# A change to a kernel

A Trainium2 kernel in raw Bass. Each change is traced through the code before it is run; then its result is given, and at the end why.

## The inputs

From the reference program:

~~~python
kernel_name = 'mk_seq_preln_d1_jaxref_r2_7df2fe'
_drawn_inputs = setup_inputs
def setup_inputs(seed: int=0):
    np.random.seed(seed)
    _w = jnp.asarray
    def _L0_attn_setup():
        import jax, jax.numpy as jnp
        import numpy as np
        from jax import lax
        N_EMBD = 512
        N_HEAD = 16
        HEAD_DIM = N_EMBD // N_HEAD
        EPS = 1e-06
        B, T = (4, 1024)
        def _feature_map(x):
            return jax.nn.elu(x) + 1.0
        key = jax.random.key(seed)
        ks = jax.random.split(key, 5)
        scale = 1.0 / np.sqrt(N_EMBD)
        return {'x': jax.random.normal(ks[0], (B, T, N_EMBD), jnp.float32), 'W_attn': jax.random.normal(ks[1], (N_EMBD, 3 * N_EMBD), jnp.float32) * scale, 'b_attn': jax.random.normal(ks[2], (3 * N_EMBD,), jnp.float32) * 0.01, 'W_proj': jax.random.normal(ks[3], (N_EMBD, N_EMBD), jnp.float32) * scale, 'b_proj': jax.random.normal(ks[4], (N_EMBD,), jnp.float32) * 0.01}
    _L0_attn_in = _L0_attn_setup()
    def _L0_ffn_setup():
        import jax, jax.numpy as jnp
        import numpy as np
        FP8_MAX = 448.0
        SCALE = 1.0
        _FP8_DTYPE = getattr(jnp, 'float8_e4m3fn', jnp.float16)
        def quantize_e4m3(t, scale):
            return jnp.clip(t / scale, -FP8_MAX, FP8_MAX).astype(_FP8_DTYPE)
        key = jax.random.key(seed)
        kx, kw = jax.random.split(key)
        B, N, C, F = (8, 2048, 512, 512)
        x = jax.random.normal(kx, (B, N, C), dtype=jnp.float32)
        weight = jax.random.normal(kw, (F, C), dtype=jnp.float32) * 0.02
        bias = jnp.zeros((F,), dtype=jnp.float32)
        return {'x': x, 'weight': weight, 'bias': bias}
    _L0_ffn_in = _L0_ffn_setup()
    _d = {'L0_attn_x': _L0_attn_in['x'], 'L0_attn_W_attn': _L0_attn_in['W_attn'], 'L0_attn_b_attn': _L0_attn_in['b_attn'], 'L0_attn_W_proj': _L0_attn_in['W_proj'], 'L0_attn_b_proj': _L0_attn_in['b_proj'], 'L0_ffn_weight': _L0_ffn_in['weight'], 'L0_ffn_bias': _L0_ffn_in['bias']}
    _x0 = _d['L0_attn_x']
    _d['L0_attn_x'] = jax.random.normal(jax.random.fold_in(jax.random.key(seed), 1), (8, 1024, 512), dtype=_x0.dtype)
    del _x0
    return _d
def setup_inputs(seed=0):
    import zlib
    import numpy as np
    out = dict(_drawn_inputs(seed))
    spreads = {'L0_ffn_bias': (0.0, 0.1)}
    factors = {'L0_attn_b_attn': 4.521, 'L0_attn_b_proj': 4.684}
    for name, (base, spread) in spreads.items():
        noise = np.random.default_rng([zlib.crc32(name.encode()), seed]).standard_normal(out[name].shape)
        drawn = base * np.exp(spread * noise) if base else spread * noise
        out[name] = jnp.asarray(drawn.astype(out[name].dtype))
    for name, factor in factors.items():
        out[name] = (out[name] * factor).astype(out[name].dtype)
    return out
~~~

## The kernel

This version passes the check below. Parts that the changes do not touch are left out, as marked.

~~~python
from contextlib import ExitStack
import concourse.bass as bass
from concourse import mybir
ALU = mybir.AluOpType
ACT = mybir.ActivationFunctionType
AX = mybir.AxisListType
F32 = mybir.dt.float32
F32R = mybir.dt.float32r
F16 = mybir.dt.float16
BF16 = mybir.dt.bfloat16
F8 = mybir.dt.float8e4
I32 = mybir.dt.int32
D = 512
B = 8
T = 1024
P = 128
NT = B * T // P
NB = NT // 4
PER = T // P
LN_EPS = 1e-5
DEN_EPS = 1e-6
NX = 14
NR = 3
ORDER = (0, 4, 1, 5, 2, 6, 3, 7, 8, 9, 10, 11)
ORDER_0 = (0, 1, 2, 3, 4, 5, 6, 7, 8, 9, 10, 11)
FEATURES = (0, 4, 1, 5, 2, 6, 3, 7)
FEATURES_0 = (0, 1, 2, 3, 4, 5, 6, 7)
XB_ORDER = (*(m for n in range(8) for m in (n + 8, n)), *range(16, NT))
def qkv_count(j, i):
    return 12 * j + (ORDER if j else ORDER_0).index(i) + 1
def phi_count(j, i):
    return 8 * j + (FEATURES if j else FEATURES_0).index(i) + 1
def xb_count(m):
    return XB_ORDER.index(m) + 1
def state_count(n):
    return n + 1 - (n + 1) // PER
def tail(n):
    return n >= NT - 4
def dve_heads(n):
    return 3 if tail(n) else 1
def masked_dve(n, h):
    return n + 1 if not tail(n) else NT - 4 + 3 * (n - NT + 4) + h + 1
def masked_act(n, h):
    return 3 * n + h if not tail(n) else 3 * (NT - 4) + n - NT + 5
class Engine:
    def __init__(self, e):
        self.e = e
        self.seen = {}
    def wait_ge(self, sem, value):
        if self.seen.get(sem.name, 0) < value:
            self.e.wait_ge(sem, value)
            self.seen[sem.name] = value
def build(nc, x_d, wa_d, ba_d, wp_d, bp_d, wf_d, bf_d, out_d):
    ctx = ExitStack()
    with ctx:
        def sb(name, shape, dt):
            return ctx.enter_context(nc.sbuf_tensor(name, shape, dt))
        def psum(name):
            return ctx.enter_context(nc.psum_tensor(name, [P, 512], F32))
        def sem(name):
            return ctx.enter_context(nc.semaphore(f"s_{name}"))
        xs = sb("xs", [P, NX, D], F32)
        xn = sb("xn", [P, 2, D], F32)
        xnhl = sb("xnhl", [P, 4, 2, D], F16)
        xt = sb("xt", [P, 8, D], F16)
        qkv = [sb(f"qkv{i}", [P, 12, D], F32) for i in range(2)]
        ktok = sb("ktok", [P, 2, D], F32)
        rel = sb("rel", [P, 2, D], F32)
        sm = sb("sm", [P, 4, D], F32)
        state = sb("state", [P, 2, D], F32)
        cum = sb("cum", [P, 4, D], F32)
        carry = sb("carry", [P, 4], F32)
        rden = [sb(f"rden{i}", [P, 4, D], F32) for i in range(2)]
        y = sb("y", [P, D], F32)
        yh = sb("yh", [P, 2, D], F16)
        yl = sb("yl", [P, 2, D], F16)
# ... lines 77 to 86 left out
        causal = sb("causal", [P, P], BF16)
        pick = sb("pick", [P, 8, 4], F32)
        lend = sb("lend", [P, 4, P], BF16)
        part = sb("part", [P, 2, 16], F32)
        less = sb("less", [P, 4], F32)
        ident = sb("ident", [P, P], F32)
# ... lines 93 to 95 left out
        bf = sb("bf", [P, D], F32)
        half = sb("half", [P, 1], F32)
        st1 = sb("st1", [P, 4, 12], F32)
        st2 = sb("st2", [P, 4, 12], F32)
        wm = sb("wm", [P, 36], F32)
        R = [psum(f"R{i}") for i in range(NR)]
        S = [psum(f"S{i}") for i in range(4)]
        Y = psum("Y")
        xth, xtl = xt[:, 0:4, :], xt[:, 4:8, :]
        UN = [wm[:, 7 * i + 4:7 * i + 5] for i in range(4)]
        UP = [wm[:, 7 * i + 5:7 * i + 6] for i in range(4)]
        UN_V, UN_P = wm[:, 33:34], wm[:, 34:35]
        raw = qkv[1][:, :, :].rearrange("p a n -> p (a n)").rearrange("p (k n) -> p k n", k=4)
        raw_p = xs[:, NX - 4:NX, :]
# ... lines 110 to 117 left out
        s_wf, s_wp, s_bqk, s_bva, s_bias = sem("wf"), sem("wp"), sem("bqk"), sem("bva"), sem("bias")
# ... lines 119 to 121 left out
        s_t1, s_qkv, s_den, s_lent, s_score = sem("t1"), sem("qkv"), sem("den"), sem("lent"), sem("score")
        s_ktr, s_delta, s_av, s_proj = sem("ktr"), sem("delta"), sem("av"), sem("proj")
        s_ffn, s_t2, s_most = sem("ffn"), sem("t2"), sem("most")
        s_xth, s_wh, s_relu, s_whi = sem("xth"), sem("wh"), sem("relu"), sem("whi")
        s_xhi, s_ktok, s_dene = sem("xhi"), sem("ktok"), sem("dene")
        s_top16, s_mid16, s_rden = sem("top16"), sem("mid16"), sem("rden")
        s_scopy, s_wph, s_x28, s_x2b = sem("scopy"), sem("wph"), sem("x28"), sem("x2b")
        s_yh, s_o16 = sem("yh"), sem("o16")
        s_bn1, s_var1, s_bn2, s_var2 = sem("bn1"), sem("var1"), sem("bn2"), sem("var2")
        s_peak, s_all, s_range, s_up = sem("peak"), sem("all"), sem("range"), sem("up")
        s_xtl = sem("xtl")
        s_wl, s_wfd, s_phi, s_vs, s_bv = sem("wl"), sem("wfd"), sem("phi"), sem("vs"), sem("bv")
        s_xlo, s_v, s_scan, s_carry = sem("xlo"), sem("v"), sem("scan"), sem("carry")
        s_wpl, s_dinv, s_rest, s_third, s_less = sem("wpl"), sem("dinv"), sem("rest"), sem("third"), sem("less")
        s_smd, s_state, s_y, s_x1, s_res = sem("smd"), sem("state"), sem("y"), sem("x1"), sem("res")
        s_ident, s_causal, s_pick, s_zeros, s_half = sem("ident"), sem("causal"), sem("pick"), sem("zeros"), sem("half")
        s_rs1, s_xn, s_rs2, s_x2, s_xb, s_x1b = sem("rs1"), sem("xn"), sem("rs2"), sem("x2"), sem("xb"), sem("x1b")
        s_qc = sem("qc")
        s_sel, s_yl, s_lend, s_part = sem("sel"), sem("yl"), sem("lend"), sem("part")
        bank = {}
        def four(t):
            return t.rearrange("p (g m) -> p g m", g=4)
        def over(t):
            return t.unsqueeze(1).broadcast_to([P, 4, P])
        def inverse(j):
            a = rden[j % 2]
            b = a[:, 3, :].bitcast(BF16)
            return a[:, 0, :], b[:, 0:D], b[:, D:2 * D]
        def parts(n):
            j, c = divmod(n, 4)
            return qkv[j % 2], j, c, slice(c * P, (c + 1) * P)
        block = ctx.enter_context(nc.Block())
        @block.tensor
        def _(e):
            pe = Engine(e)
            ring = {"n": 0, "free": [None] * NR}
            def take(key, freed, value):
                r = ring["n"] % NR
                ring["n"] += 1
                if ring["free"][r]:
                    pe.wait_ge(*ring["free"][r])
                ring["free"][r] = (freed, value)
                bank[key] = R[r]
                return R[r]
            def matmul(out, a, b, start, stop):
                return e.matmul(out, a, b, start=start, stop=stop, skip_group_check=True)
            def transposes(out, ins):
                for i, a in enumerate(ins):
                    last = e.transpose(out[:, i * P:(i + 1) * P], a, ident[:, :])
                return last
            def t1(m):
                out = take(("t1", m), s_xtl, m + 1)
                pe.wait_ge(s_ident, 2)
                pe.wait_ge(s_xn, m + 1)
                transposes(out, [xn[:, m % 2, k * P:(k + 1) * P] for k in range(4)]).then_inc(s_t1, 1)
            def most(i):
                out = take(("most", i), s_all, i + 1)
                pe.wait_ge(s_ident, 2)
                pe.wait_ge(s_peak, i + 1)
                matmul(out[:, 0:P], wm[:, 7 * i:7 * i + 1].broadcast_to([P, P]), ident[:, :], True, True).then_inc(s_most, 1)
            def proj_qkv(j, i):
# ... lines 183 to 205 left out
                for m, (a, b) in enumerate(mms):
# ... lines 207 to 210 left out
                    mm = matmul(out[:, :], a, b, m == 0, m == 11)
                mm.then_inc(s_qkv, 1)
            def den(j):
                out = take(("den", j), s_dene, j + 1)
                pe.wait_ge(s_pick, 5)
                pe.wait_ge(s_qc, 4 * j + 4)
                for g in range(4):
                    mm = matmul(out[32 * g:32 * g + 32, :], pick[:, :, :].rearrange("p s h -> p (s h)"), cum[:, g, :],
                                True, True)
                mm.then_inc(s_den, 1)
            def lend_out(j, groups):
                for g in groups:
                    out = take(("lent", 4 * j + g), s_rden, 4 * j + g + 1)
                    pe.wait_ge(s_lend, 4)
                    pe.wait_ge(s_third, j + 1)
                    matmul(out[:, :], lend[:, g, :], inverse(j)[2], True, True).then_inc(s_lent, 1)
            def k_tokens(n):
                src, j, c, cols = parts(n)
                if n % PER == PER - 1:
                    return
                if n >= 2:
                    pe.wait_ge(s_y, n - 1)
                for g in range(4):
                    pe.wait_ge(s_phi, phi_count(j, 4 + g))
                transposes(Y, [src[:, 4 + g, cols] for g in range(4)]).then_inc(s_ktr, 1)
            def scores(n):
                src, j, c, cols = parts(n)
                for g in range(4):
                    pe.wait_ge(s_phi, phi_count(j, g))
                    pe.wait_ge(s_phi, phi_count(j, 4 + g))
                    for h in range(4):
                        rows = slice(32 * h, 32 * h + 32)
                        if n and g == 0:
                            if h < dve_heads(n - 1):
                                pe.wait_ge(s_smd, masked_dve(n - 1, h))
                            else:
                                pe.wait_ge(s_scopy, masked_act(n - 1, h))
                        mm = e.matmul(S[h][:, g * P:(g + 1) * P], src[rows, 4 + g, cols], src[rows, g, cols],
                                      start=True, stop=True)
                        if g == 3:
                            mm.then_inc(s_score, 1)
            def update(n):
                src, j, c, cols = parts(n)
                if n % PER == PER - 1:
                    return
                out = take(("delta", n), s_state, state_count(n))
                pe.wait_ge(s_ktok, state_count(n))
                pe.wait_ge(s_v, n + 1)
                for g in range(4):
                    for h in range(4):
                        at = (4 * g + h) * 32
                        mm = matmul(out[32 * h:32 * h + 32, 32 * g:32 * g + 32], ktok[:, n % 2, at:at + 32],
                                    src[:, 8 + c, at:at + 32], True, True)
                mm.then_inc(s_delta, 1)
            def values(n):
                src, j, c, cols = parts(n)
                first = n % PER == 0
                if n:
                    pe.wait_ge(s_y, n)
                if n + 1 < NT and (n + 1) % PER != PER - 1:
                    pe.wait_ge(s_ktok, state_count(n + 1))
                if not first:
                    pe.wait_ge(s_state, state_count(n - 1))
                    for g in range(4):
                        matmul(Y[:, g * P:(g + 1) * P], state[:, n % 2, g * P:(g + 1) * P], src[:, g, cols],
                               g == 0, False)
                pe.wait_ge(s_v, n + 1)
                for g in range(4):
                    for h in range(4):
                        if h < dve_heads(n):
                            pe.wait_ge(s_smd, masked_dve(n, h))
                        else:
                            pe.wait_ge(s_sel, masked_act(n, h))
                        col = (4 * g + h) * 32
                        mm = matmul(Y[32 * h:32 * h + 32, g * P:(g + 1) * P], src[:, 8 + c, col:col + 32],
                                    sm[:, h, g * P:(g + 1) * P], first and g == 0, True)
                mm.then_inc(s_av, 1)
            def proj(n):
                out = take(("proj", n), s_x1, n + 1)
                pe.wait_ge(s_wpl, 1)
                pe.wait_ge(s_yh, n + 1)
                for i, (b, g) in enumerate([(b, g) for b in (wph, wpl) for g in range(4)]):
                    matmul(out[:, :], yh[:, n % 2, g * P:(g + 1) * P], b[:, g, :], i == 0, False)
                pe.wait_ge(s_yl, n + 1)
                for g in range(4):
                    mm = matmul(out[:, :], yl[:, n % 2, g * P:(g + 1) * P], wph[:, g, :], False, g == 3)
                mm.then_inc(s_proj, 1)
            def t2(n):
                if n >= NT - 2:
                    out = take(("t2", n), s_x28, n + 1)
                    pe.wait_ge(s_x2, n + 1)
                    transposes(out, [x2[:, n % 2, k * P:(k + 1) * P] for k in range(4)]).then_inc(s_t2, 1)
            def ffn(n):
# ... lines 304 to 309 left out
                for k in range(4):
                    mm = matmul(out[:, :], x2t[:, n % 2, k, :], wft[:, k, :], k == 0, k == 3)
                mm.then_inc(s_ffn, 1)
            def ahead(j, s):
                if j < NB:
                    proj_qkv(j, ORDER[s])
                    if s == 10:
                        den(j)
# ... lines 318 to 355 left out
        def _(e):
            act = Engine(e)
            def copy(out, in_, **more):
                return e.activation(out, in_, ACT.Copy, **more)
# ... lines 360 to 374 left out
            def attn_weight(i):
                cols = slice(i * 256, (i + 1) * 256)
                act.wait_ge(s_up, i // 2 + 1)
                copy(wh[:, :, cols], raw[:, :, cols], scale=UP[i // 2]).then_inc(s_wh, 1)
            def proj_weight():
                act.wait_ge(s_up, 4)
                copy(wph[:, :, :], raw_p, scale=UP[3]).then_inc(s_wph, 1)
            def ffn_half():
                act.wait_ge(s_wfd, 1)
                copy(w_hi, w_f, scale=0.5, saturate=False).then_inc(s_whi, 1)
            def ln1_parts(m):
                act.wait_ge(s_xn, m + 1)
                if m >= 8:
                    act.wait_ge(s_xt[m % 4], 16 * (m // 4 - 1))
                copy(xnhl[:, m % 4, 0, :], xn[:, m % 2, :]).then_inc(s_xhi, 1)
            def den(j):
                act.wait_ge(s_den, j + 1)
                if j >= 2:
                    act.wait_ge(s_y, 4 * j - 4)
                elif j:
                    act.wait_ge(s_wft, 64)
                copy(inverse(j)[0], bank["den", j][:, :], bias=DEN_EPS).then_inc(s_dene, 1)
            def den_top(j):
                act.wait_ge(s_dinv, j + 1)
                copy(inverse(j)[1], inverse(j)[0]).then_inc(s_top16, 1)
            def den_middle(j):
                act.wait_ge(s_rest, j + 1)
                copy(inverse(j)[1], inverse(j)[0]).then_inc(s_mid16, 1)
            def lend_out(j, groups):
                for g in groups:
                    act.wait_ge(s_lent, 4 * j + g + 1)
                    copy(rden[j % 2][:, g, :], bank["lent", 4 * j + g][:, :]).then_inc(s_rden, 1)
            def k_tokens(n):
                if n % PER == PER - 1:
                    return
                act.wait_ge(s_ktr, state_count(n))
                if n >= 2 and (n - 2) % PER != PER - 1:
                    act.wait_ge(s_delta, state_count(n - 2))
                copy(ktok[:, n % 2, :], Y[:, :]).then_inc(s_ktok, 1)
            def scores(n):
                for h in range(dve_heads(n), 4):
                    act.wait_ge(s_score, 4 * n + h + 1)
                    if n:
                        act.wait_ge(s_av, n)
                    else:
                        act.wait_ge(s_qkv, 12)
                    copy(sm[:, h, :], S[h][:, :]).then_inc(s_scopy, 1)
            def t2(n):
                i = n % 2
                if n >= NT - 2:
                    act.wait_ge(s_t2, n - NT + 3)
                    act.wait_ge(s_x2b, n)
                    copy(x28[:, :], bank["t2", n][:, :], saturate=False).then_inc(s_x28, 1)
                    act.wait_ge(s_x28, n + 1)
                    act.wait_ge(s_ffn, n - 1)
                    copy(x2t[:, i, :, :], four(x28[:, :])).then_inc(s_x2b, 1)
                    return
                act.wait_ge(s_x2, n + 1)
                if n:
                    act.wait_ge(s_x2b, n)
                copy(x28[:, :], x2[:, i, :], saturate=False).then_inc(s_x28, 1)
                act.wait_ge(s_x28, n + 1)
                if n >= 2:
                    act.wait_ge(s_x2t[i], 16 * (n // 2))
                copy(x2b[:, i, :], x28[:, :]).then_inc(s_x2b, 1)
            def values(n):
                act.wait_ge(s_y, n + 1)
                if n >= 2:
                    act.wait_ge(s_proj, n - 1)
                copy(yh[:, n % 2, :], y[:, :]).then_inc(s_yh, 1)
            def ffn(n):
                act.wait_ge(s_ffn, n + 1)
                if n >= 2:
                    act.wait_ge(s_res, n - 1)
                copy(o16[:, n % 2, :], bank["ffn", n][:, :]).then_inc(s_o16, 1)
            def ahead(j, s):
                if j < NB:
                    if s < 8:
                        phi(j, ORDER[s])
                    if s == 10:
                        den(j)
            for m in range(4):
                act.wait_ge(s_t1, m + 1)
                copy(xt0[:, 0:4, m * P:(m + 1) * P], four(bank["t1", m][:, :])).then_inc(s_xth, 1)
            attn_weight(0)
            attn_weight(1)
# ... lines 461 to 477 left out
            den(0)
            den_top(0)
            den_middle(0)
            for n in range(NT + 2):
                j, c = divmod(n, 4)
                if n < NT:
                    ahead(j + 1, 3 * c)
                    scores(n)
                    if n + 8 < NT:
                        ln1_parts(n + 8)
                    if n == 0:
                        proj_weight()
                    ahead(j + 1, 3 * c + 1)
                    if c == 0:
# ... lines 492 to 510 left out
        def _(e):
            dve = Engine(e)
            def stats(src, row, s_bn, s_var, n):
                e.bn_stats(row[:, 0:6], src).then_inc(s_bn, 1)
                dve.wait_ge(s_bn, 2 * n + 1)
                e.bn_aggr(row[:, 6:8], row[:, 0:6]).then_inc(s_bn, 1)
                dve.wait_ge(s_bn, 2 * n + 2)
                e.tensor_scalar(row[:, 8:9], row[:, 6:7], -1.0, None, ALU.mult)
                e.tensor_scalar(row[:, 9:10], row[:, 7:8], LN_EPS, None, ALU.add).then_inc(s_var, 1)
            def ln1(m):
                dve.wait_ge(s_x[m % NX], 16 * (m // NX + 1))
                if m >= 4:
                    dve.wait_ge(s_xn, m - 3)
                stats(xs[:, m % NX, :], st1[:, m % 4, :], s_bn1, s_var1, m)
            def ln1_parts(m):
                dve.wait_ge(s_xhi, m - 3)
                if m >= 8:
                    dve.wait_ge(s_xt[m % 4], 16 * (m // 4 - 1))
                e.tensor_tensor(xnhl[:, m % 4, 1, :], xn[:, m % 2, :], xnhl[:, m % 4, 0, :],
                                ALU.subtract).then_inc(s_xlo, 1)
            def phi(j, i):
                u = phi_count(j, i)
                dve.wait_ge(s_relu, u)
                e.scalar_tensor_tensor(qkv[j % 2][:, i, :], qkv[j % 2][:, i, :], 1.0, rel[:, (u - 1) % 2, :],
                                       ALU.min, ALU.add).then_inc(s_phi, 1)
            def v_out(j, t):
                dve.wait_ge(s_qkv, qkv_count(j, 8 + t))
                dve.wait_ge(s_bv, 1)
                if j >= 2:
                    dve.wait_ge(s_av, 4 * j - 4)
                e.scalar_tensor_tensor(qkv[j % 2][:, 8 + t, :], bank["qkv", j, 8 + t][:, :], UN_V, bv[:, :],
                                       ALU.mult, ALU.add).then_inc(s_v, 1)
            def denominators(j, g):
# ... lines 544 to 549 left out
                if j % 2:
                    dve.wait_ge(s_carry, 4 * (j // 2) + g + 1)
                    e.tensor_tensor_scan(c, k, k, carry[:, g:g + 1], ALU.add, ALU.bypass).then_inc(s_scan, 1)
                else:
                    e.tensor_tensor_scan(c, k, k, 0.0, ALU.add, ALU.bypass).then_inc(s_scan, 1)
                    dve.wait_ge(s_scan, u + 1)
                    e.tensor_copy(carry[:, g:g + 1], c[:, D - 1:D]).then_inc(s_carry, 1)
            def invert(j):
                dve.wait_ge(s_dene, j + 1)
                inv = inverse(j)[0]
                e.reciprocal(inv, inv).then_inc(s_dinv, 1)
            def den_rest(j):
                inv, top, _ = inverse(j)
                dve.wait_ge(s_less, 2)
                dve.wait_ge(s_top16, j + 1)
                e.scalar_tensor_tensor(inv, top, less[:, 2:3], inv, ALU.mult, ALU.add).then_inc(s_rest, 1)
            def den_third(j):
                rest, mid, three = inverse(j)
                dve.wait_ge(s_mid16, j + 1)
                e.scalar_tensor_tensor(three, mid, less[:, 3:4], rest, ALU.mult, ALU.add).then_inc(s_third, 1)
            def scores(n):
                for h in range(dve_heads(n)):
                    dve.wait_ge(s_score, 4 * n + h + 1)
                    dve.wait_ge(s_causal, 2)
                    if n:
                        dve.wait_ge(s_av, n)
                    else:
                        dve.wait_ge(s_qkv, 12)
                    e.tensor_tensor(four(sm[:, h, :]), four(S[h][:, :]), over(causal[:, :]),
                                    ALU.mult).then_inc(s_smd, 1)
            def update(n):
                if n % PER == PER - 1:
                    return
                dve.wait_ge(s_delta, state_count(n))
                dve.wait_ge(s_zeros, 1)
                if n:
                    dve.wait_ge(s_av, n)
                if n % PER:
                    dve.wait_ge(s_state, state_count(n - 1))
                for h in range(4):
                    rows = slice(32 * h, 32 * h + 32)
                    fresh = four(bank["delta", n][rows, 0:P])
                    new = four(state[rows, (n + 1) % 2, :])[:, :, rows]
                    old = four(state[rows, n % 2, :])[:, :, rows]
                    if n % PER == 0:
                        a = e.tensor_copy(new, fresh)
                    else:
                        a = e.tensor_tensor(new, fresh, old, ALU.add)
                a.then_inc(s_state, 1)
            def values(n):
                j, c = divmod(n, 4)
                dve.wait_ge(s_av, n + 1)
                dve.wait_ge(s_rden, 4 * j + 4)
                if n:
                    dve.wait_ge(s_yl, n)
                    dve.wait_ge(s_yh, n)
                e.tensor_tensor(four(y[:, :]), four(Y[:, :]), rden[j % 2][:, :, c * P:(c + 1) * P],
                                ALU.mult).then_inc(s_y, 1)
            def proj(n):
                x = xs[:, n % NX, :]
                dve.wait_ge(s_proj, n + 1)
                dve.wait_ge(s_xb, xb_count(n))
                e.scalar_tensor_tensor(x, bank["proj", n][:, :], UN_P, x, ALU.mult, ALU.add).then_inc(s_x1, 1)
                dve.wait_ge(s_x1, n + 1)
                if n >= 4:
                    dve.wait_ge(s_x2, n - 3)
                stats(x, st2[:, n % 4, :], s_bn2, s_var2, n)
            def ffn(n):
                x = xs[:, n % NX, :]
                dve.wait_ge(s_o16, n + 1)
                dve.wait_ge(s_x1b, n + 1)
                e.tensor_tensor(x, o16[:, n % 2, :], x, ALU.add).then_inc(s_res, 1)
            def ahead(j, s):
                if j < NB:
                    if s < 8:
                        phi(j, ORDER[s])
                    else:
                        v_out(j, s - 8)
                    if s in (2, 4, 6, 8):
                        denominators(j, (s - 2) // 2)
            def peak(src, dst, axes):
                return e.tensor_reduce(dst, src, axes, ALU.max, apply_absolute_value=True)
            def pow2(dst, src):
                return e.tensor_scalar(dst.bitcast(I32), src.bitcast(I32), 0x7F800000, None, ALU.bitwise_and)
            def scale(i):
                at = 7 * i
                dve.wait_ge(s_most, i + 1)
                e.tensor_reduce(wm[:, at + 1:at + 2], bank["most", i][:, 0:P], AX.X, ALU.max).then_inc(s_all, 1)
                dve.wait_ge(s_all, i + 1)
                e.tensor_scalar(wm[:, at + 2:at + 3], wm[:, at + 1:at + 2], 2.0 ** -80, 2.0 ** 80,
                                ALU.max, ALU.min).then_inc(s_range, 1)
                dve.wait_ge(s_range, 3 * i + 1)
                pow2(wm[:, at + 3:at + 4], wm[:, at + 2:at + 3]).then_inc(s_range, 1)
                dve.wait_ge(s_range, 3 * i + 2)
                e.tensor_scalar(wm[:, at + 4:at + 5], wm[:, at + 3:at + 4], 2.0 ** -13, None,
                                ALU.mult).then_inc(s_range, 1)
                dve.wait_ge(s_range, 3 * i + 3)
                e.reciprocal(wm[:, at + 5:at + 6], wm[:, at + 4:at + 5]).then_inc(s_up, 1)
            def attn_peak(i):
                dve.wait_ge(s_wa[i], 16)
                peak(raw[:, :, i * D:(i + 1) * D], wm[:, 7 * i:7 * i + 1], AX.XY).then_inc(s_peak, 1)
            def t1_parts(m):
                cols = slice(m * P, (m + 1) * P)
                dve.wait_ge(s_xth, m + 1)
                e.tensor_tensor(xt0[:, 4:8, cols], four(bank["t1", m][:, :]), xt0[:, 0:4, cols],
                                ALU.subtract).then_inc(s_xtl, 1)
            def attn_weight(i):
                cols = slice(i * 256, (i + 1) * 256)
                dve.wait_ge(s_wh, i + 1)
                e.scalar_tensor_tensor(wl[:, :, cols], raw[:, :, cols], UP[i // 2], wh[:, :, cols],
                                       ALU.mult, ALU.subtract).then_inc(s_wl, 1)
            def v_scale():
# ... lines 662 to 665 left out
                e.scalar_tensor_tensor(wm[:, 29:30], wm[:, 17:18], 2.0 * D, wm[:, 28:29],
                                       ALU.mult, ALU.add).then_inc(s_vs, 1)
                dve.wait_ge(s_vs, 2)
                pow2(wm[:, 30:31], wm[:, 29:30]).then_inc(s_vs, 1)
                dve.wait_ge(s_vs, 3)
                e.tensor_scalar(wm[:, 31:32], wm[:, 30:31], 2.0 ** -14, None, ALU.mult).then_inc(s_vs, 1)
                dve.wait_ge(s_vs, 4)
                e.reciprocal(wm[:, 32:33], wm[:, 31:32]).then_inc(s_vs, 1)
                dve.wait_ge(s_vs, 5)
                e.tensor_tensor(UN_V, UN[2], wm[:, 32:33], ALU.mult)
                e.tensor_scalar(bv[:, :], bv[:, :], wm[:, 32:33], None, ALU.mult).then_inc(s_bv, 1)
            def proj_peak():
                dve.wait_ge(s_wp, 16)
                peak(raw_p, wm[:, 21:22], AX.XY).then_inc(s_peak, 1)
            def proj_scale():
                scale(3)
                dve.wait_ge(s_up, 4)
                e.tensor_tensor(UN_P, UN[3], wm[:, 31:32], ALU.mult)
            def proj_weight():
                dve.wait_ge(s_wph, 1)
                e.scalar_tensor_tensor(wpl[:, :, :], raw_p, UP[3], wph[:, :, :],
                                       ALU.mult, ALU.subtract).then_inc(s_wpl, 1)
            def ffn_low():
                dve.wait_ge(s_wf, 16)
                e.tensor_scalar(w_f, w_f, 448.0, -448.0, ALU.min, ALU.max).then_inc(s_wfd, 1)
                dve.wait_ge(s_wfd, 1)
                e.tensor_scalar(w_lo, w_f, 240.0, -240.0, ALU.min, ALU.max, saturate=False).then_inc(s_wfd, 1)
            def ffn_high():
                dve.wait_ge(s_whi, 1)
                dve.wait_ge(s_wfd, 2)
                e.scalar_tensor_tensor(w_hi, w_hi, 2.0, w_lo, ALU.mult, ALU.subtract, saturate=False).then_inc(s_wfd, 1)
                dve.wait_ge(s_wfd, 3)
                e.tensor_scalar(w_hi, w_hi, 1.5 * 2.0 ** 23, -1.5 * 2.0 ** 23, ALU.add, ALU.add,
                                saturate=False).then_inc(s_wfd, 1)
                dve.wait_ge(s_wfd, 4)
                e.tensor_tensor(w_b, w_hi, w_lo, ALU.add).then_inc(s_wfd, 1)
            def parts_less():
                dve.wait_ge(s_part, 3)
                e.tensor_reduce(less[:, 0:2], part[:, :, :], AX.X, ALU.add).then_inc(s_less, 1)
                dve.wait_ge(s_less, 1)
                e.tensor_scalar(less[:, 2:3], less[:, 0:1], -1.0, None, ALU.add)
                e.scalar_tensor_tensor(less[:, 3:4], less[:, 0:1], -1.0, less[:, 1:2], ALU.add, ALU.add).then_inc(s_less, 1)
            for m in range(4):
                ln1(m)
# ... lines 710 to 750 left out
            den_third(0)
            for n in range(NT + 2):
                j, c = divmod(n, 4)
                if n < NT:
                    if n + 8 < NT:
                        ln1(n + 8)
                    ahead(j + 1, 3 * c)
                    scores(n)
                    if j + 1 == NB:
                        proj(n - 1)
                    if n + 8 < NT:
                        ln1_parts(n + 8)
                    if n == 0:
                        ffn_low()
# ... lines 765 to 786 left out
        def _(e):
            pool = Engine(e)
            def norm(dst, src, row, s_rs, s_done, n):
                e.tensor_tensor(row[:, 10:11], row[:, 9:10], half[:, :], ALU.pow).then_inc(s_rs, 1)
                pool.wait_ge(s_rs, n + 1)
                return e.tensor_scalar(dst, src, row[:, 8:9], row[:, 10:11], ALU.add, ALU.mult).then_inc(s_done, 1)
            def ln1(m):
                pool.wait_ge(s_var1, m + 1)
                pool.wait_ge(s_half, 1)
                if 2 <= m < 6:
                    pool.wait_ge(s_t1, m - 1)
                elif m >= 6:
                    pool.wait_ge(s_xlo, m - 5)
                norm(xn[:, m % 2, :], xs[:, m % NX, :], st1[:, m % 4, :], s_rs1, s_xn, m)
            def add_bp(m):
                x = xs[:, m % NX, :]
                pool.wait_ge(s_xn, m + 1)
                pool.wait_ge(s_bias, 32)
                e.tensor_tensor(x, x, bp[:, :], ALU.add).then_inc(s_xb, 1)
            def denominators(j, g):
                u = 4 * j + g
                c = cum[:, g, :]
                if j % 2:
                    pool.wait_ge(s_scan, u + 1)
                else:
                    pool.wait_ge(s_carry, 4 * (j // 2) + g + 1)
                pool.wait_ge(s_phi, phi_count(j, g))
                e.tensor_tensor(c, c, qkv[j % 2][:, g, :], ALU.mult).then_inc(s_qc, 1)
            def scores(n):
                for h in range(dve_heads(n), 4):
                    pool.wait_ge(s_scopy, masked_act(n, h))
                    e.affine_select(out=four(sm[:, h, :]), in_=four(sm[:, h, :]), compare_op=ALU.is_ge, fill=0.0,
                                    base=0, pattern=[[0, 4], [1, P]], channel_multiplier=-1).then_inc(s_sel, 1)
            def values(n):
                pool.wait_ge(s_yh, n + 1)
                if n >= 2:
                    pool.wait_ge(s_proj, n - 1)
                e.tensor_tensor(yl[:, n % 2, :], y[:, :], yh[:, n % 2, :], ALU.subtract).then_inc(s_yl, 1)
            def proj(n):
                x = xs[:, n % NX, :]
                pool.wait_ge(s_var2, n + 1)
                if n >= 2:
                    pool.wait_ge(s_x28, n - 1)
                norm(x2[:, n % 2, :], x, st2[:, n % 4, :], s_rs2, s_x2, n)
                pool.wait_ge(s_x2, n + 1)
                e.tensor_tensor(x, x, bf[:, :], ALU.add).then_inc(s_x1b, 1)
            def after(j, s):
                if j < NB and s in (2, 4, 6, 8):
                    denominators(j, (s - 2) // 2)
            e.memset(ident[:, :], 0.0).then_inc(s_ident, 1)
            pool.wait_ge(s_ident, 1)
            e.affine_select(out=ident[:, :], in_=ident[:, :], compare_op=ALU.not_equal, fill=1.0, base=0,
                            pattern=[[-1, P]], channel_multiplier=1).then_inc(s_ident, 1)
            e.memset(half[:, :], -0.5).then_inc(s_half, 1)
            for m in range(4):
                ln1(m)
            e.memset(causal[:, :], 1.0).then_inc(s_causal, 1)
            pool.wait_ge(s_causal, 1)
            e.affine_select(out=causal[:, :], in_=causal[:, :], compare_op=ALU.is_ge, fill=0.0, base=0,
                            pattern=[[1, P]], channel_multiplier=-1).then_inc(s_causal, 1)
            e.memset(pick[:, :, :], 0.0).then_inc(s_pick, 1)
            for h in range(4):
                pool.wait_ge(s_pick, h + 1)
                e.memset(pick[32 * h:32 * h + 32, :, h:h + 1], 1.0).then_inc(s_pick, 1)
            pool.wait_ge(s_pick, 5)
            e.memset(state[:, :, :], 0.0).then_inc(s_zeros, 1)
            e.memset(part[:, :, :], 0.0).then_inc(s_part, 1)
            for i in range(2):
                pool.wait_ge(s_part, i + 1)
                p = part[:, i, :].rearrange("p (g h) -> p g h", g=4)
                e.affine_select(out=p, in_=p, compare_op=ALU.not_equal, fill=1.0, base=-4 * i,
                                pattern=[[-32, 4], [-1, 4]], channel_multiplier=1).then_inc(s_part, 1)
            e.memset(lend[:, :, :], 0.0).then_inc(s_lend, 1)
            for i in range(3):
                pool.wait_ge(s_lend, i + 1)
                w = lend[:, :, :].rearrange("p g (h n) -> p g h n", h=4)
                e.affine_select(out=w, in_=w, compare_op=ALU.not_equal, fill=1.0, base=-4 * i,
                                pattern=[[-32, 4], [-1, 4], [0, 32]], channel_multiplier=1).then_inc(s_lend, 1)
            for m in range(4, 8):
                ln1(m)
            for g in range(4):
                denominators(0, g)
            for n in range(NT + 1):
                j, c = divmod(n, 4)
                if n < NT:
                    if n + 8 < NT:
                        ln1(n + 8)
                        add_bp(n + 8)
                    after(j + 1, 3 * c)
                    scores(n)
                    if j + 1 == NB:
                        proj(n - 1)
                    if n < 8:
                        add_bp(n)
                    after(j + 1, 3 * c + 1)
                if n == NT:
# ... lines 883 to 889 left out
        def _(e):
            sp = Engine(e)
            def load_x(m):
                if m >= NX:
                    sp.wait_ge(s_out[m % NX], 16 * (m // NX))
                elif m >= NX - 4:
                    sp.wait_ge(s_wpl, 1)
                e.dma_start(xs[:, m % NX, :], x_d[m * P:(m + 1) * P, :]).then_inc(s_x[m % NX], 16)
            def t1(m):
                j, t = divmod(m, 4)
                sp.wait_ge(s_xlo, m - 3)
                if j >= 2:
                    sp.wait_ge(s_qkv, qkv_count(j - 1, 8 + t))
                e.dma_start(xt[:, :, t * P:(t + 1) * P], xnhl[:, t, :, :].rearrange("p a n -> p (a n)"),
                            transpose=True).then_inc(s_xt[t], 16)
            def t2(n):
                if n < NT - 2:
                    sp.wait_ge(s_x2b, n + 1)
                    if n >= 2:
                        sp.wait_ge(s_ffn, n - 1)
                    e.dma_start(x2t[:, n % 2, :, :], x2b[:, n % 2, :], transpose=True).then_inc(s_x2t[n % 2], 16)
            def attn_weight(i):
                cols = slice(i * D, (i + 1) * D)
                e.dma_start(raw[:, :, cols], wa_d[:, cols].rearrange("(k p) n -> p k n", p=P)).then_inc(s_wa[i], 16)
            for m in range(4):
                load_x(m)
            attn_weight(0)
            attn_weight(1)
            e.dma_start(bqk[:, :], ba_d[0:2 * D].rearrange("(i p) -> p i", p=P),
                        allow_slow_non_contiguous=True).then_inc(s_bqk, 16)
            load_x(4)
            load_x(5)
            attn_weight(2)
            e.dma_start(bv[:, :], ba_d[2 * D:3 * D].partition_broadcast(P)).then_inc(s_bva, 16)
            load_x(6)
            load_x(7)
            e.dma_start(raw_p, wp_d.rearrange("(k p) n -> p k n", p=P)).then_inc(s_wp, 16)
            load_x(8)
            load_x(9)
            e.dma_start(bp[:, :], bp_d.partition_broadcast(P)).then_inc(s_bias, 16)
            e.dma_start(bf[:, :], bf_d.partition_broadcast(P)).then_inc(s_bias, 16)
            e.dma_start(w_f, wf_d.rearrange("(k p) n -> p k n", p=P)).then_inc(s_wf, 16)
            for t in range(4):
                t1(4 + t)
            for n in range(NT + 2):
# ... lines 935 to 946 left out
                if n == 0:
                    sp.wait_ge(s_wfd, 5)
                    for f in range(4):
                        e.dma_start(wft[:, :, f * P:(f + 1) * P], w_b[:, f, :], transpose=True).then_inc(s_wft, 16)
                if n >= 2:
                    m = n - 2
# ... lines 953 to 956 left out
_INS = ["L0_attn_x", "L0_attn_W_attn", "L0_attn_b_attn", "L0_attn_W_proj", "L0_attn_b_proj", "L0_ffn_weight",
        "L0_ffn_bias"]
def kernel(**inputs):
# ... lines 960 to 964 left out
    for name in _INS:
# ... lines 966 to 969 left out
        args.append(nc.dram_tensor(f"in_{name}", a.shape, mybir.dt.from_np(a.dtype), kind="ExternalInput").ap())
    args.append(nc.dram_tensor("out_0", (B * T, D), F32, kind="ExternalOutput").ap())
# ... lines 972 to 975 left out
~~~

## The check

Each version is built for the chip and then run in the instruction-level simulator with its race detector on. The run must end, and the outputs must be finite and agree with the reference within bounds. A version can fail by a data race, a semaphore race, a deadlock, NaN or inf, wrong values, a read of memory that it has not written, or a refusal by the build. The simulator fills memory that was never written with NaN and refuses most reads of bytes that still belong to an earlier tile. The race detector takes semaphore waits and drains, with what follows from them, as order. Queue order serves between TensorE's matmuls and transposes, except in the row-tile case below; on another engine it does not order a compute instruction's write after an earlier compute instruction's read, whatever the distance. It also counts as data races, when nothing orders them, two engines on one PSUM bank and 32-partition quadrant, reads included; two matmuls from different row tiles of one tiling mode into one bank and quadrant; and two Pool instructions in which different Q7 cores both read or both write the same 16 partitions, the cores being counted from each operand's start partition. A wait on an engine's compute instruction covers its earlier compute instructions. Most reads of SBUF or PSUM bytes last written under another tensor's name are refused, padding included.

## Change 1, to the kernel above

~~~diff
--- before.py
+++ after.py
@@ -20,7 +20,7 @@
 LN_EPS = 1e-5
 DEN_EPS = 1e-6
 NX = 14
-NR = 3
+NR = 4
 ORDER = (0, 4, 1, 5, 2, 6, 3, 7, 8, 9, 10, 11)
 ORDER_0 = (0, 1, 2, 3, 4, 5, 6, 7, 8, 9, 10, 11)
 FEATURES = (0, 4, 1, 5, 2, 6, 3, 7)
@@ -67,7 +67,7 @@
         ktok = sb("ktok", [P, 2, D], F32)
         rel = sb("rel", [P, 2, D], F32)
         sm = sb("sm", [P, 4, D], F32)
-        state = sb("state", [P, 2, D], F32)
+        state = sb("state", [P, 2, P], F32)
         cum = sb("cum", [P, 4, D], F32)
         carry = sb("carry", [P, 4], F32)
         rden = [sb(f"rden{i}", [P, 4, D], F32) for i in range(2)]
@@ -99,8 +99,8 @@
         st2 = sb("st2", [P, 4, 12], F32)
         wm = sb("wm", [P, 36], F32)
         R = [psum(f"R{i}") for i in range(NR)]
-        S = [psum(f"S{i}") for i in range(4)]
-        Y = psum("Y")
+        S = ctx.enter_context(nc.psum_tensor("S", [P, 4, D], F32))
+        Y = S[:, :, 0:P]
         xth, xtl = xt[:, 0:4, :], xt[:, 4:8, :]
         UN = [wm[:, 7 * i + 4:7 * i + 5] for i in range(4)]
         UP = [wm[:, 7 * i + 5:7 * i + 6] for i in range(4)]
@@ -134,7 +134,7 @@
         s_xlo, s_v, s_scan, s_carry = sem("xlo"), sem("v"), sem("scan"), sem("carry")
         s_wpl, s_dinv, s_rest, s_third, s_less = sem("wpl"), sem("dinv"), sem("rest"), sem("third"), sem("less")
         s_smd, s_state, s_y, s_x1, s_res = sem("smd"), sem("state"), sem("y"), sem("x1"), sem("res")
-        s_ident, s_causal, s_pick, s_zeros, s_half = sem("ident"), sem("causal"), sem("pick"), sem("zeros"), sem("half")
+        s_ident, s_causal, s_pick, s_half = sem("ident"), sem("causal"), sem("pick"), sem("half")
         s_rs1, s_xn, s_rs2, s_x2, s_xb, s_x1b = sem("rs1"), sem("xn"), sem("rs2"), sem("x2"), sem("xb"), sem("x1b")
         s_qc = sem("qc")
         s_sel, s_yl, s_lend, s_part = sem("sel"), sem("yl"), sem("lend"), sem("part")
@@ -218,34 +218,30 @@
                     mm = matmul(out[32 * g:32 * g + 32, :], pick[:, :, :].rearrange("p s h -> p (s h)"), cum[:, g, :],
                                 True, True)
                 mm.then_inc(s_den, 1)
-            def lend_out(j, groups):
-                for g in groups:
-                    out = take(("lent", 4 * j + g), s_rden, 4 * j + g + 1)
+            def lend_out(j, heads):
+                for h in heads:
+                    out = take(("lent", 4 * j + h), s_rden, 4 * j + h + 1)
                     pe.wait_ge(s_lend, 4)
                     pe.wait_ge(s_third, j + 1)
-                    matmul(out[:, :], lend[:, g, :], inverse(j)[2], True, True).then_inc(s_lent, 1)
+                    matmul(out[:, :], lend[:, h, :], inverse(j)[2], True, True).then_inc(s_lent, 1)
             def k_tokens(n):
                 src, j, c, cols = parts(n)
                 if n % PER == PER - 1:
                     return
-                if n >= 2:
-                    pe.wait_ge(s_y, n - 1)
+                out = take(("ktok", n), s_ktok, state_count(n))
                 for g in range(4):
                     pe.wait_ge(s_phi, phi_count(j, 4 + g))
-                transposes(Y, [src[:, 4 + g, cols] for g in range(4)]).then_inc(s_ktr, 1)
+                transposes(out, [src[:, 4 + g, cols] for g in range(4)]).then_inc(s_ktr, 1)
             def scores(n):
                 src, j, c, cols = parts(n)
+                if n:
+                    pe.wait_ge(s_y, n)
                 for g in range(4):
                     pe.wait_ge(s_phi, phi_count(j, g))
                     pe.wait_ge(s_phi, phi_count(j, 4 + g))
                     for h in range(4):
                         rows = slice(32 * h, 32 * h + 32)
-                        if n and g == 0:
-                            if h < dve_heads(n - 1):
-                                pe.wait_ge(s_smd, masked_dve(n - 1, h))
-                            else:
-                                pe.wait_ge(s_scopy, masked_act(n - 1, h))
-                        mm = e.matmul(S[h][:, g * P:(g + 1) * P], src[rows, 4 + g, cols], src[rows, g, cols],
+                        mm = e.matmul(S[:, h, g * P:(g + 1) * P], src[rows, 4 + g, cols], src[rows, g, cols],
                                       start=True, stop=True)
                         if g == 3:
                             mm.then_inc(s_score, 1)
@@ -265,25 +261,26 @@
             def values(n):
                 src, j, c, cols = parts(n)
                 first = n % PER == 0
-                if n:
-                    pe.wait_ge(s_y, n)
-                if n + 1 < NT and (n + 1) % PER != PER - 1:
-                    pe.wait_ge(s_ktok, state_count(n + 1))
+                for h in range(4):
+                    if h < dve_heads(n):
+                        pe.wait_ge(s_smd, masked_dve(n, h))
+                    else:
+                        pe.wait_ge(s_scopy, masked_act(n, h))
                 if not first:
                     pe.wait_ge(s_state, state_count(n - 1))
                     for g in range(4):
-                        matmul(Y[:, g * P:(g + 1) * P], state[:, n % 2, g * P:(g + 1) * P], src[:, g, cols],
-                               g == 0, False)
+                        for h in range(4):
+                            rows = slice(32 * h, 32 * h + 32)
+                            matmul(Y[32 * g:32 * g + 32, h, :], state[rows, n % 2, 32 * g:32 * g + 32],
+                                   src[rows, g, cols], True, False)
                 pe.wait_ge(s_v, n + 1)
-                for g in range(4):
-                    for h in range(4):
-                        if h < dve_heads(n):
-                            pe.wait_ge(s_smd, masked_dve(n, h))
-                        else:
-                            pe.wait_ge(s_sel, masked_act(n, h))
+                for h in range(4):
+                    if h >= dve_heads(n):
+                        pe.wait_ge(s_sel, masked_act(n, h))
+                    for g in range(4):
                         col = (4 * g + h) * 32
-                        mm = matmul(Y[32 * h:32 * h + 32, g * P:(g + 1) * P], src[:, 8 + c, col:col + 32],
-                                    sm[:, h, g * P:(g + 1) * P], first and g == 0, True)
+                        mm = matmul(Y[32 * g:32 * g + 32, h, :], src[:, 8 + c, col:col + 32],
+                                    sm[:, h, g * P:(g + 1) * P], first, True)
                 mm.then_inc(s_av, 1)
             def proj(n):
                 out = take(("proj", n), s_x1, n + 1)
@@ -400,17 +397,17 @@
             def den_middle(j):
                 act.wait_ge(s_rest, j + 1)
                 copy(inverse(j)[1], inverse(j)[0]).then_inc(s_mid16, 1)
-            def lend_out(j, groups):
-                for g in groups:
-                    act.wait_ge(s_lent, 4 * j + g + 1)
-                    copy(rden[j % 2][:, g, :], bank["lent", 4 * j + g][:, :]).then_inc(s_rden, 1)
+            def lend_out(j, heads):
+                for h in heads:
+                    act.wait_ge(s_lent, 4 * j + h + 1)
+                    copy(rden[j % 2][:, h, :], bank["lent", 4 * j + h][:, :]).then_inc(s_rden, 1)
             def k_tokens(n):
                 if n % PER == PER - 1:
                     return
                 act.wait_ge(s_ktr, state_count(n))
                 if n >= 2 and (n - 2) % PER != PER - 1:
                     act.wait_ge(s_delta, state_count(n - 2))
-                copy(ktok[:, n % 2, :], Y[:, :]).then_inc(s_ktok, 1)
+                copy(ktok[:, n % 2, :], bank["ktok", n][:, :]).then_inc(s_ktok, 1)
             def scores(n):
                 for h in range(dve_heads(n), 4):
                     act.wait_ge(s_score, 4 * n + h + 1)
@@ -418,7 +415,7 @@
                         act.wait_ge(s_av, n)
                     else:
                         act.wait_ge(s_qkv, 12)
-                    copy(sm[:, h, :], S[h][:, :]).then_inc(s_scopy, 1)
+                    copy(sm[:, h, :], S[:, h, :]).then_inc(s_scopy, 1)
             def t2(n):
                 i = n % 2
                 if n >= NT - 2:
@@ -481,8 +478,8 @@
             for n in range(NT + 2):
                 j, c = divmod(n, 4)
                 if n < NT:
+                    scores(n)
                     ahead(j + 1, 3 * c)
-                    scores(n)
                     if n + 8 < NT:
                         ln1_parts(n + 8)
                     if n == 0:
@@ -575,27 +572,21 @@
                         dve.wait_ge(s_av, n)
                     else:
                         dve.wait_ge(s_qkv, 12)
-                    e.tensor_tensor(four(sm[:, h, :]), four(S[h][:, :]), over(causal[:, :]),
+                    e.tensor_tensor(four(sm[:, h, :]), four(S[:, h, :]), over(causal[:, :]),
                                     ALU.mult).then_inc(s_smd, 1)
             def update(n):
                 if n % PER == PER - 1:
                     return
                 dve.wait_ge(s_delta, state_count(n))
-                dve.wait_ge(s_zeros, 1)
                 if n:
                     dve.wait_ge(s_av, n)
                 if n % PER:
                     dve.wait_ge(s_state, state_count(n - 1))
-                for h in range(4):
-                    rows = slice(32 * h, 32 * h + 32)
-                    fresh = four(bank["delta", n][rows, 0:P])
-                    new = four(state[rows, (n + 1) % 2, :])[:, :, rows]
-                    old = four(state[rows, n % 2, :])[:, :, rows]
-                    if n % PER == 0:
-                        a = e.tensor_copy(new, fresh)
-                    else:
-                        a = e.tensor_tensor(new, fresh, old, ALU.add)
-                a.then_inc(s_state, 1)
+                new, old, fresh = state[:, (n + 1) % 2, :], state[:, n % 2, :], bank["delta", n][:, 0:P]
+                if n % PER == 0:
+                    e.tensor_copy(new, fresh).then_inc(s_state, 1)
+                else:
+                    e.tensor_tensor(new, fresh, old, ALU.add).then_inc(s_state, 1)
             def values(n):
                 j, c = divmod(n, 4)
                 dve.wait_ge(s_av, n + 1)
@@ -603,7 +594,7 @@
                 if n:
                     dve.wait_ge(s_yl, n)
                     dve.wait_ge(s_yh, n)
-                e.tensor_tensor(four(y[:, :]), four(Y[:, :]), rden[j % 2][:, :, c * P:(c + 1) * P],
+                e.tensor_tensor(four(y[:, :]), Y, rden[j % 2][:, :, c * P:(c + 1) * P],
                                 ALU.mult).then_inc(s_y, 1)
             def proj(n):
                 x = xs[:, n % NX, :]
@@ -675,7 +666,7 @@
                 e.tensor_tensor(UN_V, UN[2], wm[:, 32:33], ALU.mult)
                 e.tensor_scalar(bv[:, :], bv[:, :], wm[:, 32:33], None, ALU.mult).then_inc(s_bv, 1)
             def proj_peak():
-                dve.wait_ge(s_wp, 16)
+                dve.wait_ge(s_wp, 64)
                 peak(raw_p, wm[:, 21:22], AX.XY).then_inc(s_peak, 1)
             def proj_scale():
                 scale(3)
@@ -754,8 +745,8 @@
                 if n < NT:
                     if n + 8 < NT:
                         ln1(n + 8)
+                    scores(n)
                     ahead(j + 1, 3 * c)
-                    scores(n)
                     if j + 1 == NB:
                         proj(n - 1)
                     if n + 8 < NT:
@@ -848,8 +839,6 @@
             for h in range(4):
                 pool.wait_ge(s_pick, h + 1)
                 e.memset(pick[32 * h:32 * h + 32, :, h:h + 1], 1.0).then_inc(s_pick, 1)
-            pool.wait_ge(s_pick, 5)
-            e.memset(state[:, :, :], 0.0).then_inc(s_zeros, 1)
             e.memset(part[:, :, :], 0.0).then_inc(s_part, 1)
             for i in range(2):
                 pool.wait_ge(s_part, i + 1)
@@ -859,9 +848,9 @@
             e.memset(lend[:, :, :], 0.0).then_inc(s_lend, 1)
             for i in range(3):
                 pool.wait_ge(s_lend, i + 1)
-                w = lend[:, :, :].rearrange("p g (h n) -> p g h n", h=4)
+                w = lend[:, :, :].rearrange("p h (g n) -> p h g n", g=4)
                 e.affine_select(out=w, in_=w, compare_op=ALU.not_equal, fill=1.0, base=-4 * i,
-                                pattern=[[-32, 4], [-1, 4], [0, 32]], channel_multiplier=1).then_inc(s_lend, 1)
+                                pattern=[[-1, 4], [-32, 4], [0, 32]], channel_multiplier=1).then_inc(s_lend, 1)
             for m in range(4, 8):
                 ln1(m)
             for g in range(4):
@@ -872,8 +861,8 @@
                     if n + 8 < NT:
                         ln1(n + 8)
                         add_bp(n + 8)
+                    scores(n)
                     after(j + 1, 3 * c)
-                    scores(n)
                     if j + 1 == NB:
                         proj(n - 1)
                     if n < 8:
@@ -923,7 +912,9 @@
             e.dma_start(bv[:, :], ba_d[2 * D:3 * D].partition_broadcast(P)).then_inc(s_bva, 16)
             load_x(6)
             load_x(7)
-            e.dma_start(raw_p, wp_d.rearrange("(k p) n -> p k n", p=P)).then_inc(s_wp, 16)
+            wp_h = wp_d.rearrange("(g h i) n -> h g i n", g=4, h=4)
+            for h in range(4):
+                e.dma_start(raw_p[:, h, :], wp_h[h]).then_inc(s_wp, 16)
             load_x(8)
             load_x(9)
             e.dma_start(bp[:, :], bp_d.partition_broadcast(P)).then_inc(s_bias, 16)
~~~

### Trace

1. Hunks in order.
- `NR` 3→4: the ring gains bank `R3`.
- `state` shrinks to `[P, 2, P]`.
- `S` becomes one PSUM tensor `[P, 4, D]`; `Y = S[:, :, 0:P]` aliases columns 0:128 of each of its banks.
- `s_zeros` removed.
- PE `lend_out` renamed index; `k_tokens` takes a ring bank freed by `s_ktok`; `scores` waits `s_y >= n`; `values` writes `Y[32g:32g+32, h, :]`.
- ACT: `k_tokens` reads `bank["ktok", n]`, `scores` reads `S[:, h, :]`, `scores` moves before `ahead`.
- DVE: `scores` reads `S[:, h, :]`; `update` is one op; `values` reads `Y`; `s_wp` waits 64; `scores` moves before `ahead`.
- Pool: `state` memset and its `s_pick` wait removed; `lend` pattern swapped; `scores` moves before `after`.
- SP: `raw_p` loaded by four DMAs on `s_wp`.

2. PSUM space: four ring banks plus 4×512×4 B = 8 KiB for `S` gives 16384 B, exactly 8 banks. `S[:, h, :]` is bank-aligned, since each `R` is 2 KiB.

3. Can `scores(n)` overwrite `S` before tile n−1 is consumed? PE waits `s_y >= n`. DVE `values(n-1)` increments it after reading `Y`, behind `s_av >= n`. PE `values(n-1)` increments `s_av` after waiting `s_smd`/`s_scopy` for all four heads. The chain orders every earlier reader and also the earlier `Y` writes from other row tiles. For n=1 the wait is `s_y >= 1`, for n=63 `s_y >= 63`.

4. Can `values(n)` write `Y` while bank h is still being evacuated? At n=5 it waits `s_smd >= 6` and `s_scopy >= 16, 17, 18`, the counts of heads 1..3. At n=63 `masked_dve(63,2) = 60+9+3 = 72` and `masked_act(63,3) = 180+4 = 184`, the final totals. Each evacuation waited `s_score >= 4n+h+1`, so the score writes into bank h are complete too. The DVE read of bank 0 runs alongside g=3 matmuls into banks 1..3 only.

5. Row tiles inside `values`. The state matmul for (g,h) reads partitions 32h:32h+32, so it is row tile h, writing bank h, quadrant g. Each bank and quadrant gets one row tile in that loop. The following value matmul for (g,h) has K=128 and M=32, a different tiling mode, into the same bank and quadrant. Is that pair a race? The stated bank rule counts different row tiles "of one tiling mode", which these are not. The Trainium skill, "TensorE: Matmul & The Clock Gate", states that matmuls start and end in program order. For h=0 both start at row 0. For h=1..3 the pair rests on queue order between a 32-row tile and a full-row matmul, with no semaphore between. The full-row matmul spans row group h itself, so it is not a disjoint row tile. The order is probably accepted, with some doubt left.

6. Accumulation bits. The Trainium skill, "PSUM — Partial Sum Buffer", says `first_mm` clears the bits over the bank on the written quadrants only. State matmul (g,h) with `start=True` clears bank h, quadrant g, and sets columns 0:128. No other `start` touches that region before the value matmul adds with `first` False. At n=0 and n=8 each value matmul has `start=True` and overwrites the dead scores. Shapes: lhsT `[32,32]`, rhs `[32,128]`, out `[32,128]` at partition 32g.

7. State layout. PE `update` writes `out[32h+d, 32g+e]`, all of columns 0:128 on 128 partitions. `new` copies that whole block, so `state[rows, n%2, 32g:32g+32]` is k-dim by v-dim for head 4g+h, matching `src[rows, g, cols]`. Is `state` read unwritten now that the memset is gone? `update(0)` copies into slot 1; `values(1)` reads slot 1 after `s_state >= 1`; `update(1)` reads slot 1 and writes slot 0; `values(2)` reads slot 0 after `s_state >= 2`. At n=7 there is no update, and n=8 is `first`. The overwrite of slot (n+1)%2 follows its PE reader through `s_av >= n`.

8. Values. `y[32g+e, h*128+t]` holds feature (4g+h)·32+e. `wp_h[h]` is `[g, i, n]`, so `raw_p[32g+i, h, :]` is row (4g+h)·32+i, and `proj` pairs `yh` block k with `wph[:, k, :]`: a match. Both DMA sides hold 128×512 fp32 in the same order; the source has three dims with a contiguous last one. For `lend`, the predicate is `p - 4i - h - 32g == 0`, putting 1 at partition 32g+4i+h, slice h, columns 32g:32g+32. `den` row 32g+4s+h holds head (g,h), so `rden[32g+e, h, t]` is the inverse for head 4g+h. In DVE `values` all operands are `[P,4,128]`, with one PSUM input spanning four banks.

9. `s_wp`: four increments of 16, and the printed waiter needs the full 64, which no partial set meets. The destinations `xs[:, 10+h, :]` are disjoint.

10. Removed `pool.wait_ge(s_pick, 5)`. Is there a Pool–Pool race? The last pick memset writes partitions 96:128 as an operand starting at 96. Counted from the start partition, cores 0 and 1 write partitions 96–111 and 112–127. The next Pool instruction was formerly the `state` memset behind that wait. It is now `e.memset(part[:, :, :], 0.0)`, 128 partitions from 0, in which cores 6 and 7 write partitions 96–127. The last wait before it is `s_pick >= 4`, issued ahead of the h=3 memset, which covers only increments up to h=2. Nothing lies between the h=3 memset and the `part` memset. The check counts two Pool instructions in which different Q7 cores both write the same 16 partitions as a data race, without requiring equal bytes. The removed wait protected no `state` data, since `pick` and `state` are separate tensors; it ordered exactly this pair of core assignments. The next wait, `s_part >= 1`, comes after both instructions. This unordered pair exists on every schedule, in the setup.

11. Ring with `ktok`. The slot is freed by `s_ktok >= state_count(n)`, which ACT increments on the copy: n=0 gives 1, n=8 gives 8. The dropped `s_y` and `s_ktok` waits guarded only the old shared `Y`.

12. Reordered `scores`. Could it deadlock? PE `scores(n)` needs DVE `values(n-1)`, and ACT, DVE and Pool `scores(n)` now precede `ahead`. A cycle would need a wait on `ahead(j+1, 3c)` work ahead of `scores(n)`, such as PE blocking on a ring slot freed by it; four slots lessen that. The PE main loop and the loop tails are left out, so this cannot be followed further.

13. Weighing. Space, accumulation, layout and the `S`/`Y` handover close on quoted lines. The fault in step 10 is independent of timing and arises in the Pool preamble, before the first `values` with state at n=1, where the doubt of step 5, also a data race, would appear. A deadlock is not shown by the printed lines. The forecast is a data race between the h=3 `pick` memset and the `part` memset.

Verdict before the run: it fails with a data race (chance of passing: 14 in 100).

### Result

The version failed with a data race.

~~~text
RaceCondition: Serialization hazard (Pool instruction with Q7 core 0 writing SBUF partitions 96-111 then Pool instruction with Q7 core 6 writing SBUF partitions 96-111): the earlier instruction is Pool instruction #23 and engine Pool is only synchronized with Pool instructions through #22 when the current instruction issues; two Q7 cores both reading, or both writing, the same 16 SBUF partitions at the same time can corrupt data and hang the Pool engine (seen on trn2 hardware). Make the Pool engine wait for the earlier instruction's completion before it issues the current one.
Earlier instruction:
I-14338 :  PL Memset wait:S[s_pick]>=4 out=[dt.float32@pick_set+3075:[[32, 32], [4, 8]]] mode=Const constant=1065353216  update:S[s_pick]++1
Current instruction:
I-14339 :  PL Memset out=[dt.float32@part_set:[[32, 128], [1, 32]]] mode=Const constant=0  update:S[s_part]++1
~~~

## Trying a fix

Step 10 of the trace found this fault. The message's I-14338 is its h=3 pick memset, Pool instruction #23, waiting s_pick >= 4; I-14339 is the part memset. Synchronization through #22 is that same wait, and cores 0 and 6 on partitions 96-111 are its two core counts. A wait for s_pick >= 5 between the two must return.

~~~diff
--- before.py
+++ after.py
@@ -840,4 +840,5 @@
                 pool.wait_ge(s_pick, h + 1)
                 e.memset(pick[32 * h:32 * h + 32, :, h:h + 1], 1.0).then_inc(s_pick, 1)
+            pool.wait_ge(s_pick, 5)
             e.memset(part[:, :, :], 0.0).then_inc(s_part, 1)
             for i in range(2):
~~~

The wait for s_pick >= 5 returns only once the h=3 memset is complete, so the part memset starts behind it. Five increments exist before it, so it cannot block, and no memory is added. What remains is what the first fault may hide: the row-tile pair of step 5 in values, and a deadlock from the moved scores against left-out loop lines. Neither is shown by a printed line, so a pass is likelier. Chance of passing: 77 in 100.

The patched version passed the check.

The run confirms that the restored wait for `s_pick >= 5` clears the reported pair and that no second fault stops the check; the patched version was not run on a chip. The patch cures the fault, since the `part` memset now issues behind the completed h=3 memset. It gives up only the overlap of those two Pool memsets, and nothing else of the change.

## Why change 1 failed

The rule comes from the message and the check: two Pool instructions in which different Q7 cores both read or both write the same 16 partitions need a wait or an explicit drain between them, with cores counted from each operand's start partition. Before the change, `pool.wait_ge(s_pick, 5)` stood after the `pick` loop and ordered the last `pick` memset before the next Pool write; the change deleted it together with the `state` memset.

On the chip: the message claims corruption and hangs seen on trn2. The Trainium skill, "GPSIMD Engine Reference", agrees that consecutive Pool instructions are no barrier between cores.

The trace in hindsight. The forecast before the first run was right. Step 10 decided it.

The patched version differs from the failing one only by the restored wait, so it keeps the state-then-value matmul pairs of step 5 and the reordered `scores` of step 12. The check accepts the first, and the simulator run ends; on a chip both are not run. Step 5 closed on a guess about how the check treats the two tiling modes. Step 12 stopped at left-out lines, and step 9 speaks only of the waiter that is printed.

To carry over. When a Pool block is deleted, check what its leading wait ordered: two Pool instructions whose operands start at different partitions, so that different Q7 cores both read or both write the same 16 partitions, need a completion wait or an explicit drain between them, in either order and even for different tensors.
